# A change to a kernel

A Trainium2 kernel in raw Bass. Each change is traced through the code before it is run; then its result is given, and at the end why.

## The inputs

From the reference program:

~~~python
kernel_name = 'mk_xattn_ffn_d1_seqx_r4_57d4df'
~~~

The reference program's inputs, by name, type and shape:

~~~text
x: float32 [16, 112, 256]
ctx_1024: float32 [16, 375, 256]
mask_BxS2_ik0: int32 [16, 375]
L0_xattn_Wq: float32 [256, 256]
L0_xattn_bq: float32 [256]
L0_xattn_Wk: float32 [256, 256]
L0_xattn_bk: float32 [256]
L0_xattn_Wv: float32 [256, 256]
L0_xattn_bv: float32 [256]
L0_xattn_Wo: float32 [256, 256]
L0_xattn_bo: float32 [256]
L0_ffn_router_w: float32 [256, 8]
L0_ffn_w1: float32 [8, 256, 512]
L0_ffn_w2: float32 [8, 512, 256]
~~~

## The kernel

This version passes the check below. Parts that the changes do not touch are left out, as marked.

~~~python
from contextlib import ExitStack
import concourse.bass as bass
from concourse import mybir
F32 = mybir.dt.float32
F32R = mybir.dt.float32r
I32 = mybir.dt.int32
ALU = mybir.AluOpType
ACT = mybir.ActivationFunctionType
AX = mybir.AxisListType
P = 128
B, S, D = 16, 112, 256
C = 375
CP = C + 1
H, DK = 16, 16
E, F = 8, 512
KD = D // P
KF = F // P
KT = 3
CT = C // KT
PAIRS = H // 2
QUADS = H // 4
T = B * S
NT = T // P
GB = 4
NG = B // GB
SG = GB * S
TG = 2 * P
NTG = T // TG
TOP = 2
STEPS = T * TOP // TG + E - 1
LOOP_STEPS = (STEPS - 5) // 2
NEG = -1.0e9
NEG_HI = -1000079360.0
NEG_LO = NEG - NEG_HI
LN_EPS = 1e-5
GATE_EPS = 1e-9
PARTS = 3
HALF = H // 2
R_MASK, R_MAX, ROWS = 96, 98, 100
RINGS = 3
VC = 32
MAGIC = 0x5f3759df
BK_ST, BK_MAX, BK_KV, BK_OUT = 0, 3, 5, 7
BK_AT = BK_MAX + 1
BK_T, BK_LT, BK_L, BK_RANK, BK_Y = 6, 5, 4, 6, 4
N_FILLS = 8
class Batch:
    def __init__(self, i, off):
        self.i, self.off = i, off
        self.par, self.turn, self.n = off % 2, i + off // 2, 2 * i + off
        self.ring, self.lap = off % RINGS, off // RINGS
    def after(self, k):
        return Batch(self.i, self.off + k)
def xattn_moe_kernel(nc, x_rows, x_tiles, ctx_t, mask, wq_t, wk_t, wv_t, wo_t, bq, bk, bv, bo,
                     router_w, w1, w2, out):
    ctx = ExitStack()
    with ctx:
        def sem(name):
            return ctx.enter_context(nc.semaphore(name))
        base = (nc.sbuf_base + 63) // 64 * 64
        cursor = {"at": base, "top": base}
        def sb(name, shape, dt=F32):
            size = 4
            for n in shape[1:]:
                size *= n
            off = cursor["at"]
            cursor["at"] += (size + 63) // 64 * 64
            cursor["top"] = max(cursor["top"], cursor["at"])
            return nc.alloc_sbuf_tensor_at(name, shape, dt, offset=off)
        ident = sb("ident", [P, P])
        th = sb("attn_t_hi", [P, KD, T], F32R)
        tl = sb("attn_t_lo", [P, KD, T], F32R)
        wh = sb("attn_w_hi", [P, 4, KD, D], F32R)
        wl = sb("attn_w_lo", [P, 4, KD, D], F32R)
        rw_raw = sb("router_raw", [P, KD, E])
        rwh = sb("router_hi", [P, KD, E], F32R)
# ... lines 77 to 94 left out
        def expert_buffers(p):
            return (sb(f"w1_hi{p}", [P, KD, F], F32R), sb(f"w1_lo{p}", [P, KD, F], F32R),
                    sb(f"w2_hi{p}", [P, KF, D], F32R), sb(f"w2_lo{p}", [P, KF, D], F32R))
# ... lines 98 to 100 left out
        attn_start = cursor["at"]
        c_raw = [sb(f"ctx_raw{p}", [P, KD, CP]) for p in range(2)]
        ch = [sb(f"ctx_hi{p}", [P, KD, CP], F32R) for p in range(2)]
        cl = [sb(f"ctx_lo{p}", [P, KD, CP], F32R) for p in range(2)]
        keep = [sb(f"keep{p}", [P, CP]) for p in range(2)]
        kf = sb("k_f32", [P, KD, CP])
        kh = sb("k_hi", [P, KD, CP], F32R)
        kl = sb("k_lo", [P, KD, CP], F32R)
        ks = [sb(f"k_stack{p}", [P, HALF, CP], F32R) for p in range(RINGS - 1)]
        qs = [sb(f"q_stack{p}", [P, HALF, 2 * S], F32R) for p in range(RINGS - 1)]
        vx = [sb(f"v_wide{p}", [CT, KT, H, VC]) for p in range(2)]
        pf_at = cursor["at"]
        pf = [sb(f"probs{p}", [CT, KT, 4 * S]) for p in range(2)]
        pf_end, cursor["at"] = cursor["at"], pf_at
        m_all = sb("mask_all", [B, CP], I32)
        keep_all = sb("keep_all", [B, CP])
        m_rows = sb("mask_rows", [B, 4, CP], F32R)
        masked = sb("masked", [B, CP])
        assert cursor["at"] <= pf_end, "the masks lie where the probabilities come"
        cursor["at"] = pf_end
# ... lines 121 to 130 left out
        queries_end, cursor["at"] = cursor["at"], xr_at
        ks.append(sb(f"k_stack{RINGS - 1}", [P, HALF, CP], F32R))
        qs.append(sb(f"q_stack{RINGS - 1}", [P, HALF, 2 * S], F32R))
        assert cursor["at"] <= xr_at + 4 * (B * D + KD * SG), "the last ring lies where x and the first q_hi were"
        cursor["at"] = queries_end
        cursor["at"] = attn_start
        x2 = sb("x2", [P, NT, D])
        assert cursor["at"] <= attn_start + 6 * KD * CP * 4, "x2 lies where the context's parts were"
        hf = [sb(f"h_f32{p}", [P, KF, TG]) for p in range(2)]
        hh = [sb(f"h_hi{p}", [P, KF, TG], F32R) for p in range(2)]
# ... lines 141 to 177 left out
        ps = ctx.enter_context(nc.psum_tensor("ps", [P, 8, 512], F32))
        mask_scratch = nc.dram_tensor("mask_scratch", [B, 4, CP], F32).ap()
        keep_scratch = nc.dram_tensor("keep_scratch", [B, CP], F32).ap()
        q_scratch = nc.dram_tensor("q_scratch", [KD, PARTS, P, T], F32).ap()
        sorted_x = nc.dram_tensor("sorted_x", [STEPS * TG, D], F32).ap()
        sorted_y = nc.dram_tensor("sorted_y", [STEPS * TG, D], F32).ap()
# ... lines 184 to 197 left out
        mask_in, mask_pad, masked_set, mask_rows_ready, mask_written = (sem(n) for n in (
            "mask_in", "mask_pad", "masked_set", "mask_rows_ready", "mask_written"))
        kproj_done, kf_ready, kh_ready, kl_ready = (sem(n) for n in (
            "kproj_done", "kf_ready", "kh_ready", "kl_ready"))
        vproj_done, vx_ready = (sem(n) for n in (
            "vproj_done", "vx_ready"))
# ... lines 204 to 239 left out
        def early(b, n):
            return isinstance(b.n, int) and b.n < n
        def has(b):
            return not isinstance(b.n, int) or 0 <= b.n < B
        def is_step(t):
            return not isinstance(t.n, int) or 0 <= t.n < STEPS
        def block_rows(rows_of, t):
            return rows_of[bass.ds(TG * t.n, TG), :].rearrange("(n p) d -> p n d", p=P)
        @block.sync
        def _(sp):
            def load_ctx(b):
                if not early(b, 2):
                    sp.wait_ge(ch_ready, b.n - 1)
                    sp.wait_ge(cl_ready, b.n - 1)
                for k in range(KD):
                    sp.dma_start(c_raw[b.par][:, k, 0:C], ctx_t[k, :, bass.ds(b.n, 1), :]
                                 .rearrange("p a n -> p (a n)")).then_inc(ctx_in[b.par], 16)
            def load_keep(b):
                if not early(b, 2):
                    sp.wait_ge(kf_ready, KD * (b.n - 1))
                sp.dma_start(keep[b.par][:, :], keep_scratch[bass.ds(b.n, 1), :].to_broadcast([P, CP]))\
                    .then_inc(keep_in[b.par], 16)
            def stack_queries(b):
# ... lines 263 to 271 left out
                sp.dma_start(ks[b.ring][R_MASK:ROWS, :, :].bitcast(F32),
                             mask_scratch[b.n:b.n + 1, :, :].rearrange("a p n -> p a n")
                             .to_broadcast([4, HALF, CP])).then_inc(q_stacked[b.ring], 16)
            def stack_keys(b):
                for c, src in enumerate((kh, kh, kl)):
                    if c != 1:
                        sp.wait_ge((kh_ready, kl_ready)[c // 2], b.n + 1)
                    for a in range(2):
                        row = DK * (PARTS * a + c)
                        sp.dma_start(ks[b.ring][row:row + DK, :, :].bitcast(F32), src[:, a, :].bitcast(F32))\
                            .then_inc(k_stacked[b.ring], 16)
            def stack_max(b):
                for r in range(2):
                    sp.wait_ge(mx_ready, 2 * b.n + r + 1)
                    sp.dma_start(qs[b.ring][R_MAX + r:R_MAX + r + 1, :, :].bitcast(F32)
                                 .rearrange("p q (a n) -> p (q a) n", a=2), mx[:, r, :].bitcast(F32))\
                        .then_inc(mx_stacked[b.ring], 16)
            def turn(b):
                if has(b.after(2)):
                    stack_queries(b.after(2))
                    stack_keys(b.after(2))
                if has(b.after(4)):
                    load_ctx(b.after(4))
                    load_keep(b.after(4))
                if has(b.after(1)):
                    stack_max(b.after(1))
            first = Batch(0, 0)
            def load_rows(group, done):
                sp.dma_start(xr[:, group, :], x_rows[group].rearrange("b s d -> s b d")).then_inc(done, 16)
            def load_weight(n, w):
                sp.dma_start(wraw[n], w.rearrange("k p n -> p k n")).then_inc(aw_in[n], 16)
            def write_queries(g):
                sp.wait_ge(qh_ready, g + 1)
                sp.wait_ge(ql_ready, g + 1)
                for c, src in enumerate((qh, ql, qh)):
                    for t in range(KD):
                        sp.dma_start(q_scratch[t, c, :, SG * g:SG * g + SG],
                                     src[g % 2][:, t, :].bitcast(F32)).then_inc(q_written[g % 2], 16)
# ... lines 310 to 358 left out
            def table(t):
                return slice(t.n, t.n + 1) if isinstance(t.n, int) else bass.ds(t.n, 1)
            def load_w(t, part, w, low_ready, arrived):
                e = sp.value_load(expert_of[0:1, table(t)], min_val=0, max_val=E - 1)
                if not early(t, 2):
                    sp.wait_ge(low_ready, t.n - 1)
                sp.dma_start(w_raw[t.par][part][:, :, :], w[bass.ds(e, 1), :, :, :].rearrange("a k p n -> p (a k) n"))\
                    .then_inc(arrived[t.par], 16)
            def load_w1(t):
                load_w(t, 0, w1, w1l_ready, w1_in)
            def load_w2(t):
                load_w(t, 1, w2, w2l_ready, w2_in)
            def load_block(t):
                if not early(t, 2):
                    sp.wait_ge(rt_done, t.n - 1)
                sp.dma_start(rows[t.par][:, :, :], block_rows(sorted_x, t))\
                    .then_inc(rows_in[t.par], 16)
            def step(t):
                if is_step(t.after(2)):
                    load_w1(t.after(2))
                    load_block(t.after(2))
                if is_step(t.after(1)):
                    load_w2(t.after(1))
# ... lines 382 to 401 left out
        def _(pool):
            pool.memset(m_all[:, C:CP], 0).then_inc(mask_pad, 1)
            for p in range(2):
                last = pool.memset(c_raw[p][:, :, C:CP], 0.0)
            last.then_inc(zeros_set, 1)
            pool.memset(eps_c[:, :], LN_EPS)
# ... lines 408 to 412 left out
            def ctx_low(b):
                pool.wait_ge(ch_ready, b.n + 1)
                pool.tensor_tensor(cl[b.par][:, :, :], c_raw[b.par][:, :, :], ch[b.par][:, :, :].bitcast(F32),
                                   ALU.subtract).then_inc(cl_ready, 1)
            def key_low(b):
                pool.wait_ge(kh_ready, b.n + 1)
                if not early(b, 1):
                    before = b.after(-1)
                    pool.wait_ge(k_stacked[before.ring], 96 * (before.lap + 1))
                pool.tensor_tensor(kl[:, :, :], kf[:, :, :], kh[:, :, :].bitcast(F32), ALU.subtract)\
                    .then_inc(kl_ready, 1)
# ... lines 424 to 433 left out
            def query_low(g):
                pool.wait_ge(qh_ready, g + 1)
                if g >= 2:
                    pool.wait_ge(q_written[g % 2], 96)
                pool.tensor_tensor(ql[g % 2][:, :, :], qf[:, :, :], qh[g % 2][:, :, :].bitcast(F32), ALU.subtract)\
                    .then_inc(ql_ready, 1)
            fills = [(qs[0][0:R_MASK, :, :], 0.0), (qs[0][R_MASK:ROWS, :, :], 1.0), (vx[0][:, :, :, DK:VC], 1.0),
                     (qs[1][0:R_MASK, :, :], 0.0), (qs[1][R_MASK:ROWS, :, :], 1.0), (vx[1][:, :, :, DK:VC], 1.0),
                     (qs[2][0:R_MASK, :, :], 0.0), (qs[2][R_MASK:ROWS, :, :], 1.0)]
            assert len(fills) == N_FILLS
            def fill(numbers):
                for n in numbers:
                    what, value = fills[n]
                    pool.memset(what.bitcast(F32), value).then_inc(filled, 1)
                    pool.wait_ge(filled, n + 1)
# ... lines 449 to 467 left out
            def turn(b):
                if has(b.after(2)):
                    key_low(b.after(2))
                if has(b.after(3)):
                    ctx_low(b.after(3))
# ... lines 473 to 496 left out
            def split_low(t, raw, high, low, ready, done):
                pool.wait_ge(ready, t.n + 1)
                pool.tensor_tensor(low[t.par][:, :, :], raw[:, :, :], high[t.par][:, :, :].bitcast(F32),
                                   ALU.subtract).then_inc(done, 1)
            def step(t):
                after = t.after(1)
                if is_step(after):
                    split_low(after, w_raw[after.par][0], w1h, w1l, w1h_ready, w1l_ready)
                if is_step(t):
                    split_low(t, w_raw[t.par][1], w2h, w2l, w2h_ready, w2l_ready)
# ... lines 507 to 521 left out
        def _(act):
            def attn_weight(n):
                act.wait_ge(aw_in[n], 16)
                act.copy(wh[:, n, :, :], wraw[n]).then_inc(wh_ready, 1)
            def ctx_high(b):
                act.wait_ge(ctx_in[b.par], 32 * (b.turn + 1))
                if early(b, 2):
                    act.wait_ge(zeros_set, 1)
                else:
                    act.wait_ge(vproj_done, 2 * (b.n - 1))
                act.copy(ch[b.par][:, :, :], c_raw[b.par][:, :, :]).then_inc(ch_ready, 1)
            def key_high(b):
                act.wait_ge(kf_ready, 2 * (b.n + 1))
                if not early(b, 1):
                    before = b.after(-1)
                    act.wait_ge(k_stacked[before.ring], 96 * (before.lap + 1))
                act.copy(kh[:, :, :], kf[:, :, :]).then_inc(kh_ready, 1)
            def values(b, last):
                v = vx[b.par][:, :, :, 0:DK]
                if not last:
                    if not early(b, 2):
                        act.wait_ge(pv_done, QUADS * (b.n - 1))
                    act.wait_ge(vproj_done, 2 * b.n + 1)
                    act.copy(v[:, 0:2, :, :], ps[0:CT, BK_KV, :].rearrange("p (k h d) -> p k h d", k=2, h=H))\
                        .then_inc(vx_ready, 1)
                else:
                    act.wait_ge(vproj_done, 2 * b.n + 2)
                    act.copy(v[:, 2, :, :], ps[0:CT, BK_KV + 1, 0:D].rearrange("p (h d) -> p h d", h=H))\
                        .then_inc(vx_ready, 1)
            def attn_high(b):
                act.wait_ge(at_done, b.n + 1)
                for k in range(KD):
                    act.activation(th[:, k, S * b.n:S * (b.n + 1)], ps[:, BK_AT, S * k:S * (k + 1)], ACT.Identity,
                                   bias=bv_c[:, k:k + 1]).then_inc(th_ready, 1)
            def exps(b, j):
                act.wait_ge(st_done, QUADS * b.n + j + 1)
                if not (early(b, 1) and j < 2):
                    act.wait_ge(pv_done, QUADS * b.n + j - 1)
                act.activation(pf[j % 2][:, :, :], ps[0:CT, BK_ST:BK_ST + KT, 0:4 * S], ACT.Exp).then_inc(pf_ready, 1)
            def out_copy(b):
                act.wait_ge(pv_done, QUADS * (b.n + 1))
                if not early(b, 1):
                    act.wait_ge(ott_done, b.n)
                act.copy(ot[:, :], ps[:, BK_OUT, 0:QUADS * S]).then_inc(ot_ready, 1)
            def x_std(g):
                act.wait_ge(mom_ready, GB * (g + 1))
                if g == 0:
                    act.wait_ge(ident_set, 1)
                cols = slice(GB * g, GB * (g + 1))
                act.activation(std[0:S, cols], moments[0:S, cols, 1], ACT.Sqrt, bias=eps_c[0:S, :])\
                    .then_inc(std_ready, 1)
            def x_high(g):
                act.wait_ge(xt_done, g + 1)
                if g >= 2:
                    act.wait_ge(qproj_done, 2 * (g - 1))
                act.copy(xh[g % 2][:, :, :], ps[:, 0:2, 0:SG]).then_inc(xh_ready, 1)
            def q_high(g):
                act.wait_ge(qf_ready, 2 * (g + 1))
                if g >= 2:
                    act.wait_ge(q_written[g % 2], 96)
                act.copy(qh[g % 2][:, :, :], qf[:, :, :]).then_inc(qh_ready, 1)
            first = Batch(0, 0)
            second = first.after(1)
            attn_weight(0)
            ctx_high(first)
            act.wait_ge(bias_in, 48)
            x_std(0)
            attn_weight(1)
            x_high(0)
            key_high(first)
            x_std(1)
            ctx_high(second)
            attn_weight(2)
            q_high(0)
            x_high(1)
            values(first, False)
            values(first, True)
            x_std(2)
            key_high(second)
            q_high(1)
            x_high(2)
            x_std(3)
            q_high(2)
            x_high(3)
            ctx_high(first.after(2))
            q_high(3)
            key_high(first.after(2))
            attn_weight(3)
            act.wait_ge(rw_in, 16)
            act.copy(rwh[:, :, :], rw_raw[:, :, :]).then_inc(rw_ready, 1)
            def turn(b):
                after, before = b.after(1), b.after(-1)
                if has(b.after(2)) and b.n:
                    key_high(b.after(2))
                if has(b):
                    exps(b, 0)
                if has(after):
                    values(after, False)
                if has(before):
                    out_copy(before)
                if has(b):
                    exps(b, 1)
                if has(after):
                    values(after, True)
                if has(b.after(3)):
                    ctx_high(b.after(3))
                if has(b):
                    exps(b, 2)
                if has(before):
                    attn_high(before)
                if has(b):
                    exps(b, 3)
            for b in range(B + 1):
                turn(Batch(0, b))
            def flat_high(g):
                act.wait_ge(ft_done, g + 1)
                if g >= 2:
                    act.wait_ge(route_done, g - 1)
                act.copy(fh[g % 2][:, :, :], ps[:, BK_T + g % 2, :].rearrange("p (k n) -> p k n", k=KD))\
                    .then_inc(fh_ready, 1)
            def rows_high(t):
                act.wait_ge(rt_done, t.n + 1)
                if not early(t, 2):
                    act.wait_ge(h_done, t.n - 1)
                act.copy(fh[t.par][:, :, :], ps[:, BK_T + t.par, :].rearrange("p (k n) -> p k n", k=KD))\
                    .then_inc(rh_ready, 1)
            def w1_high(t):
                act.wait_ge(w1_in[t.par], 16 * (t.turn + 1))
                if not early(t, 2):
                    act.wait_ge(h_done, t.n - 1)
                act.copy(w1h[t.par][:, :, :], w_raw[t.par][0][:, :, :]).then_inc(w1h_ready, 1)
            def silu(t):
                act.wait_ge(h_done, t.n + 1)
                if not early(t, 2):
                    act.wait_ge(hl_ready, t.n - 1)
                    act.wait_ge(y_done, t.n - 1)
                src = ps[:, 2 * t.par:2 * t.par + 2, :].rearrange("p a (b n) -> p (a b) n", b=2)
                act.activation(hf[t.par][:, :, :], src, ACT.Silu).then_inc(hf_ready, 1)
                act.activation(hh[t.par][:, :, :], src, ACT.Silu).then_inc(hh_ready, 1)
            def write_block(t):
                act.wait_ge(y_copied, t.n + 1)
                act.dma_start(block_rows(sorted_y, t), yo[t.par][:, :, :]).then_inc(y_written[t.par], 16)
            def step(t):
                if is_step(t.after(1)):
                    w1_high(t.after(1))
                if is_step(t.after(-2)):
                    write_block(t.after(-2))
                if is_step(t.after(1)):
                    rows_high(t.after(1))
                if is_step(t):
                    silu(t)
            def copy_logits_t(g):
                act.wait_ge(route_done, g + 1)
                if g >= 2:
                    act.wait_ge(logits_done, g - 1)
                act.copy(logits_t[g % 2][:, :], ps[0:E, BK_LT, 0:TG]).then_inc(lt_ready, 1)
            for g in range(NTG):
                flat_high(g)
                if g >= 1:
                    copy_logits_t(g - 1)
            copy_logits_t(NTG - 1)
            act.wait_ge(shifted_ready, 1)
            act.activation(gates[2][:, :, :], gates[1][:, :, :], ACT.Exp).then_inc(gate_exp, 1)
# ... lines 685 to 692 left out
        def _(dve):
            def attn_weight_low(n):
                dve.wait_ge(wh_ready, n + 1)
                dve.tensor_tensor(wl[:, n, :, :], wraw[n], wh[:, n, :, :].bitcast(F32), ALU.subtract)\
                    .then_inc(wl_ready, 1)
            def keys(b, t):
                if t == 0:
                    dve.wait_ge(keep_in[b.par], 16 * (b.turn + 1))
                    if not early(b, 1):
                        dve.wait_ge(kl_ready, b.n)
                dve.wait_ge(kproj_done, 2 * b.n + t + 1)
                dve.scalar_tensor_tensor(out=kf[:, t, :], in0=ps[:, BK_KV + t, 0:CP], scalar=bk_c[:, t:t + 1],
                                         in1=keep[b.par][:, :], op0=ALU.add, op1=ALU.mult).then_inc(kf_ready, 1)
            def attn_low(b):
                dve.wait_ge(th_ready, KD * (b.n + 1))
                for k in range(KD):
                    col = slice(S * b.n, S * (b.n + 1))
                    dve.scalar_tensor_tensor(out=tl[:, k, col], in0=ps[:, BK_AT, S * k:S * (k + 1)],
                                             scalar=bv_c[:, k:k + 1], in1=th[:, k, col].bitcast(F32),
                                             op0=ALU.add, op1=ALU.subtract).then_inc(tl_ready, 1)
            def maxima(b, turns):
                for s in turns:
                    dve.wait_ge(smax_done, H * b.n + s + 1)
                    if s == 0 and not early(b, 1):
                        dve.wait_ge(maxt_done, b.n)
                    dve.tensor_reduce(neg_max[:, s:s + 1], ps[0:S, BK_MAX + s % 2, 0:CP], AX.X, ALU.max,
                                      negate=True).then_inc(max_read, 1)
            def max_rows(b):
                dve.wait_ge(maxt_done, b.n + 1)
                if not early(b, 1):
                    before = b.after(-1)
                    dve.wait_ge(mx_stacked[before.ring], 32 * (before.lap + 1))
                dve.tensor_copy(mx[:, 0, :], ps[0:H, BK_MAX, 0:S]).then_inc(mx_ready, 1)
                dve.wait_ge(mx_ready, 2 * b.n + 1)
                dve.tensor_tensor(mx[:, 1, :], ps[0:H, BK_MAX, 0:S], mx[:, 0, :].bitcast(F32), ALU.subtract)\
                    .then_inc(mx_ready, 1)
            def normalise(b):
                dve.wait_ge(ott_done, b.n + 1)
                o = ps[0:S, BK_KV + 1, :].rearrange("p (q a d) -> p q a d", q=HALF, a=2)
                r = rsum[:, :].rearrange("p (q a) -> p q a", a=2)
                dve.reciprocal(r, o[:, :, :, DK]).then_inc(rsum_ready, 1)
                dve.wait_ge(rsum_ready, b.n + 1)
                if not early(b, 1):
                    dve.wait_ge(at_done, b.n)
                dve.tensor_tensor(ah[:, :].rearrange("p (a q d) -> p q a d", a=2, q=HALF), o[:, :, :, 0:DK],
                                  rsum[:, :].rearrange("p (q a b) -> p q a b", a=2, b=1)
                                  .to_broadcast([S, HALF, 2, DK]), ALU.mult).then_inc(an_ready, 1)
# ... lines 740 to 744 left out
            def x_stats(g):
                dve.wait_ge(xr_rest_in if g else xr_first_in, 16)
                for b in range(GB * g, GB * (g + 1)):
                    dve.bn_stats(stats[0:S, b, :], xr[:, b, :]).then_inc(stats_ready, 1)
                for b in range(GB * g, GB * (g + 1)):
                    dve.wait_ge(stats_ready, b + 1)
                    dve.bn_aggr(moments[0:S, b, :], stats[0:S, b, :]).then_inc(mom_ready, 1)
            def normalise_x(g):
                dve.wait_ge(std_ready, g + 1)
                cols = slice(GB * g, GB * (g + 1))
                dve.reciprocal(rstd[0:S, cols], std[0:S, cols]).then_inc(rstd_ready, 1)
                dve.wait_ge(rstd_ready, g + 1)
                for b in range(GB * g, GB * (g + 1)):
                    dve.tensor_scalar(xr[:, b, :], xr[:, b, :], moments[0:S, b, 0:1], rstd[0:S, b:b + 1],
                                      ALU.subtract, ALU.mult).then_inc(xn_ready, 1)
            def x_low(g):
                dve.wait_ge(xh_ready, g + 1)
                dve.tensor_tensor(xl[g % 2][:, :, :], ps[:, 0:2, 0:SG], xh[g % 2][:, :, :].bitcast(F32),
                                  ALU.subtract).then_inc(xl_ready, 1)
            def queries(g):
                for t in range(KD):
                    dve.wait_ge(qproj_done, 2 * g + t + 1)
                    if g and t == 0:
                        dve.wait_ge(ql_ready, g)
                    dve.tensor_scalar(qf[:, t, :], ps[:, (2, BK_OUT)[t], 0:SG], bq_c[:, t:t + 1], DK ** -0.5,
                                      ALU.add, ALU.mult).then_inc(qf_ready, 1)
            second, third = first.after(1), first.after(2)
            attn_weight_low(0)
            x_stats(0)
            normalise_x(0)
            dve.wait_ge(bias_in, 48)
            keys(first, 0)
            keys(first, 1)
            attn_weight_low(1)
            x_low(0)
            x_stats(1)
            normalise_x(1)
            queries(0)
            attn_weight_low(2)
            x_low(1)
            x_stats(2)
            normalise_x(2)
            keys(second, 0)
            keys(second, 1)
            queries(1)
            x_low(2)
            maxima(first, range(0, 8))
            x_stats(3)
            normalise_x(3)
            queries(2)
            x_low(3)
            queries(3)
            maxima(first, range(8, H))
            max_rows(first)
            keys(third, 0)
            keys(third, 1)
            attn_weight_low(3)
            dve.wait_ge(rw_ready, 1)
            dve.tensor_tensor(rwl[:, :, :], rw_raw[:, :, :], rwh[:, :, :].bitcast(F32), ALU.subtract)\
                .then_inc(rw_ready, 1)
            def turn(b):
                after, before = b.after(1), b.after(-1)
                if has(after):
                    maxima(after, range(H))
                if has(before):
                    normalise(before)
                if has(after):
                    max_rows(after)
                if has(b.after(3)):
                    keys(b.after(3), 0)
                if has(before):
                    attn_low(before)
                if has(b.after(3)):
                    keys(b.after(3), 1)
            for b in range(B + 1):
                turn(Batch(0, b))
            n_steps = [0]
            def step(ins):
                n_steps[0] += 1
                ins.then_inc(chain_step, 1)
                dve.wait_ge(chain_step, n_steps[0])
            def residual(g):
                dve.wait_ge(oproj_done, g + 1)
                dve.wait_ge(xb_ready, g + 1)
                dve.tensor_tensor(x2[:, 2 * g:2 * g + 2, :], ps[:, g, :].rearrange("p (n d) -> p n d", n=2),
                                  x2[:, 2 * g:2 * g + 2, :], ALU.add).then_inc(resid_added, 1)
                if g >= 1:
                    row_stats(g - 1)
            def row_stats(g):
                dve.wait_ge(resid_added, g + 1)
                for n in (2 * g, 2 * g + 1):
                    last = dve.bn_stats(st2[:, n, :], x2[:, n, :])
                if g == NTG - 1:
                    step(last)
            def all_rstd():
                for n in range(NT):
                    last = dve.bn_aggr(mo2[:, n, :], st2[:, n, :])
                step(last)
                var, r, t, u = nw
                step(dve.tensor_scalar(var[:, :], mo2[:, :, 1], LN_EPS, None, ALU.add))
                step(dve.tensor_scalar(t[:, :].bitcast(I32), var[:, :].bitcast(I32), 1, None,
                                       ALU.logical_shift_right))
                step(dve.tensor_scalar(r[:, :].bitcast(I32), t[:, :].bitcast(I32), -1.0, float(MAGIC),
                                       ALU.mult, ALU.add))
                for _ in range(4):
                    step(dve.tensor_tensor(t[:, :], r[:, :], r[:, :], ALU.mult))
                    step(dve.scalar_tensor_tensor(out=u[:, :], in0=t[:, :], scalar=-0.5, in1=var[:, :],
                                                  op0=ALU.mult, op1=ALU.mult))
                    step(dve.scalar_tensor_tensor(out=r[:, :], in0=u[:, :], scalar=1.5, in1=r[:, :],
                                                  op0=ALU.add, op1=ALU.mult))
            def normalise_rows(g):
                for n in (2 * g, 2 * g + 1):
                    last = dve.tensor_scalar(xn2[:, n, :], x2[:, n, :], mo2[:, n, 0:1], nw[1][:, n:n + 1],
                                             ALU.subtract, ALU.mult)
                last.then_inc(xn2_ready, 1)
            def flat_low(g):
                dve.wait_ge(fh_ready, g + 1)
                dve.tensor_tensor(fl[g % 2][:, :, :], ps[:, BK_T + g % 2, :].rearrange("p (k n) -> p k n", k=KD),
                                  fh[g % 2][:, :, :].bitcast(F32), ALU.subtract).then_inc(fl_ready, 1)
            logits, shifted, expd, picked, rest, t0, t1, second, cw = gates
            c0, c1, c2, c3 = gcol
            def wide2(col):
                return col[:, :].rearrange("p (n a) -> p n a", a=1).to_broadcast([P, NT, E])
            def first_of(src, col, dst):
                step(dve.tensor_tensor(t0[:, :, :], src, wide2(col), ALU.is_equal))
                step(dve.tensor_tensor(t1[:, :, :], t0[:, :, :], pos[:, :, :], ALU.mult))
                step(dve.tensor_reduce(c1[:, :], t1[:, :, :], AX.X, ALU.max))
                step(dve.tensor_tensor(dst, t1[:, :, :], wide2(c1), ALU.is_equal))
            def find_first():
                dve.wait_ge(logits_done, NTG)
                dve.tensor_copy(logits[:, :, :], ps[:, BK_L, 0:NT * E].rearrange("p (n e) -> p n e", n=NT))\
                    .then_inc(logits_read, 1)
                dve.wait_ge(logits_read, 1)
                step(dve.tensor_reduce(c0[:, :], logits[:, :, :], AX.X, ALU.max))
                dve.tensor_tensor(shifted[:, :, :], logits[:, :, :], wide2(c0), ALU.subtract)\
                    .then_inc(shifted_ready, 1)
                first_of(logits[:, :, :], c0, picked[:, :, :])
            def find_second():
                step(dve.scalar_tensor_tensor(out=rest[:, :, :], in0=picked[:, :, :], scalar=-3.0e38,
                                              in1=logits[:, :, :], op0=ALU.mult, op1=ALU.add))
                step(dve.tensor_reduce(c2[:, :], rest[:, :, :], AX.X, ALU.max))
                first_of(rest[:, :, :], c2, second[:, :, :])
                dve.wait_ge(tri_set, 1)
                dve.tensor_tensor(both[:, 0:NT, :], picked[:, :, :], second[:, :, :], ALU.add)\
                    .then_inc(both_ready, 1)
                dve.wait_ge(both_ready, 1)
# ... lines 891 to 909 left out
            def plan_steps():
                step(dve.tensor_tensor(passed[:, :, :], block_end[0:1, :].rearrange("p (a e) -> p a e", a=1)
                                       .to_broadcast([1, STEPS, E]), step_no[:, :, :], ALU.is_le))
                step(dve.tensor_reduce(step_expert[:, :], passed[:, :, :], AX.X, ALU.add))
                step(dve.tensor_scalar(step_expert[:, :], step_expert[:, :], float(E - 1), None, ALU.min))
                dve.tensor_copy(expert_of[:, :], step_expert[:, :]).then_inc(table_ready, 1)
# ... lines 916 to 928 left out
            def rows_low(t):
                dve.wait_ge(rh_ready, t.n + 1)
                dve.tensor_tensor(fl[t.par][:, :, :], ps[:, BK_T + t.par, :].rearrange("p (k n) -> p k n", k=KD),
                                  fh[t.par][:, :, :].bitcast(F32), ALU.subtract).then_inc(rl_ready, 1)
            def w2_high(t):
                dve.wait_ge(w2_in[t.par], 16 * (t.turn + 1))
                if not early(t, 2):
                    dve.wait_ge(y_done, t.n - 1)
                dve.tensor_copy(w2h[t.par][:, :, :], w_raw[t.par][1][:, :, :]).then_inc(w2h_ready, 1)
            def h_low(t):
                dve.wait_ge(hh_ready, t.n + 1)
                dve.tensor_tensor(hl[t.par][:, :, :], hf[t.par][:, :, :], hh[t.par][:, :, :].bitcast(F32),
                                  ALU.subtract).then_inc(hl_ready, 1)
            def copy_y(t):
                dve.wait_ge(y_done, t.n + 1)
                if not early(t, 2):
                    dve.wait_ge(y_written[t.par], 16 * t.turn)
                dve.tensor_copy(yo[t.par][:, :, :], ps[:, BK_Y + t.par, :].rearrange("p (n d) -> p n d", n=2))\
                    .then_inc(y_copied, 1)
            def expert_step(t):
                if is_step(t.after(1)):
                    rows_low(t.after(1))
                if is_step(t):
                    h_low(t)
                if is_step(t.after(-1)):
                    copy_y(t.after(-1))
                if is_step(t.after(1)):
                    w2_high(t.after(1))
            for b in range(T // TG):
                dve.memset(block_start[:, :, b:b + 1], float(TG * b))
            for e in range(E):
                dve.memset(up_to[:, e, 0:e + 1], 1.0)
                if e + 1 < E:
                    dve.memset(up_to[:, e, e + 1:E], 0.0)
            for n in range(STEPS):
                last = dve.memset(step_no[:, n, :], float(n))
            last.then_inc(consts_set, 1)
            dve.wait_ge(consts_set, 1)
            dve.wait_ge(pads_set, 1)
            for padded_w, w in ((rph, rwh), (rpl, rwl)):
                dve.tensor_copy(padded_w[:, :, 0:E], w[:, :, :].bitcast(F32)).then_inc(padded, 1)
            for g in range(NTG):
                residual(g)
            row_stats(NTG - 1)
            all_rstd()
            normalise_rows(0)
            normalise_rows(1)
            for g in range(NTG):
                flat_low(g)
                if g + 2 < NTG:
                    normalise_rows(g + 2)
            find_first()
            find_second()
            place_rows()
            plan_steps()
            weigh()
            for n in range(-1, 3):
                expert_step(Batch(0, n))
            with dve.Fori(0, LOOP_STEPS) as i:
                for off in (3, 4):
                    expert_step(Batch(i, off))
            for n in range(3 + 2 * LOOP_STEPS, STEPS + 1):
                expert_step(Batch(0, n))
            for n in range(NT):
                dve.wait_ge(chosen_in[n], 16 * TOP)
                for c in range(TOP):
                    last = dve.scalar_tensor_tensor(out=x2[:, n, :], in0=chosen[c][:, n, :],
                                                    scalar=weight[c][:, n:n + 1], in1=x2[:, n, :],
                                                    op0=ALU.mult, op1=ALU.add)
                    if c + 1 < TOP:
                        step(last)
                last.then_inc(token_done, 1)
        @block.tensor
        def _(pe):
            def product(o, terms):
                for n, (lhs, rhs) in enumerate(terms):
                    last = pe.matmul(o, lhs, rhs, start=n == 0, stop=n == len(terms) - 1)
                return last
            def project_keys(b, t):
                if t == 0:
                    pe.wait_ge(ch_ready, b.n + 1)
                    pe.wait_ge(cl_ready, b.n + 1)
                    if early(b, 4):
                        if b.n:
                            pe.wait_ge(*{1: (vx_ready, 2), 2: (kf_ready, 4), 3: (vx_ready, 4)}[b.n])
                    else:
                        pe.wait_ge(vx_ready, 2 * (b.n - 1))
                elif not early(b, 4):
                    pe.wait_ge(an_ready, b.n - 3)
                m = slice(t * P, (t + 1) * P)
                product(ps[:, BK_KV + t, 0:CP],
                        [(w[:, 0, k, m], c[b.par][:, k, :]) for k in range(KD)
                         for w, c in ((wh, ch), (wl, ch), (wh, cl))]).then_inc(kproj_done, 1)
            def project_values(b, k3):
                if k3 == 0:
                    if early(b, 1):
                        pe.wait_ge(kf_ready, 2)
                    elif has(b.after(1)):
                        pe.wait_ge(kf_ready, 2 * (b.n + 2))
                    else:
                        pe.wait_ge(an_ready, b.n - 2)
                m = slice(k3 * CT, (k3 + 1) * CT)
                last = product(ps[0:CT, BK_KV + k3 // 2, D * (k3 % 2):D * (k3 % 2) + D],
                               [(c[b.par][:, k, m], w[:, 2, k, :]) for k in range(KD)
                                for w, c in ((wh, ch), (wh, cl), (wl, ch))])
                if k3 != 0:
                    last.then_inc(vproj_done, 1)
            def head_scores(b, turns):
                for s in turns:
                    if s == 0:
                        pe.wait_ge(q_stacked[b.ring], 48 * (b.lap + 1))
                        pe.wait_ge(k_stacked[b.ring], 96 * (b.lap + 1))
                    if s >= 2:
                        pe.wait_ge(max_read, H * b.n + s - 1)
                    elif s == 0 and not early(b, 1):
                        pe.wait_ge(mx_ready, 2 * b.n)
                    elif s == 1 and not early(b, 3):
                        pe.wait_ge(tl_ready, KD * (b.n - 2))
                    a, q = s % 2, s // 2
                    pe.matmul(ps[0:S, BK_MAX + a, 0:CP], qs[b.ring][0:R_MAX, q, S * a:S * (a + 1)],
                              ks[b.ring][0:R_MAX, q, :], start=True, stop=True).then_inc(smax_done, 1)
            def max_transpose(b):
                pe.wait_ge(max_read, H * (b.n + 1))
                pe.transpose(ps[0:H, BK_MAX, 0:S], neg_max[:, :], ident[0:S, 0:S]).then_inc(maxt_done, 1)
            def quad_scores(b, j):
                if j == 0:
                    pe.wait_ge(mx_stacked[b.ring], 32 * (b.lap + 1))
                if not (early(b, 1) and j < 1):
                    pe.wait_ge(pf_ready, QUADS * b.n + j)
                for k3 in range(KT):
                    for q in range(2):
                        last = pe.matmul(ps[0:CT, BK_ST + k3, 2 * S * q:2 * S * (q + 1)],
                                         ks[b.ring][0:ROWS, 2 * j + q, k3 * CT:(k3 + 1) * CT],
                                         qs[b.ring][0:ROWS, 2 * j + q, :], start=True, stop=True)
                last.then_inc(st_done, 1)
            def quad_outputs(b, j):
                pe.wait_ge(pf_ready, QUADS * b.n + j + 1)
                if j == 0:
                    pe.wait_ge(vx_ready, 2 * (b.n + 1))
                    if not early(b, 1):
                        pe.wait_ge(ot_ready, b.n)
                for k3 in range(KT):
                    for i in range(4):
                        last = pe.matmul(ps[VC * i:VC * (i + 1), BK_OUT, S * j:S * (j + 1)],
                                         vx[b.par][:, k3, 2 * j + i // 2 + HALF * (i % 2), :], pf[j % 2][:, k3, S * i:S * (i + 1)],
                                         start=k3 == 0, stop=k3 == KT - 1, tile_position=(0, VC * i))
                last.then_inc(pv_done, 1)
            def out_transpose(b):
                pe.wait_ge(ot_ready, b.n + 1)
                if has(b.after(2)):
                    pe.wait_ge(vx_ready, 2 * (b.n + 3))
                else:
                    pe.wait_ge(an_ready, b.n)
                for j in range(QUADS):
                    last = pe.transpose(ps[0:S, BK_KV + 1, P * j:P * (j + 1)], ot[:, S * j:S * (j + 1)], ident[:, :])
                last.then_inc(ott_done, 1)
            def attn_transpose(b):
                pe.wait_ge(an_ready, b.n + 1)
                if not has(b.after(2)):
                    pe.wait_ge(tl_ready, KD * b.n)
                for k in range(KD):
                    last = pe.transpose(ps[:, BK_AT, S * k:S * (k + 1)], ah[:, k * P:(k + 1) * P], ident[0:S, 0:S])
                last.then_inc(at_done, 1)
            def turn(b):
                after, before = b.after(1), b.after(-1)
                def heads(*numbers):
                    if has(after):
                        head_scores(after, numbers)
                def scores(j):
                    if has(b):
                        quad_scores(b, j)
                def outputs(of, j):
                    if has(of):
                        quad_outputs(of, j)
                def values(k3):
                    if has(after):
                        project_values(after, k3)
                heads(0, 1)
                values(0)
                heads(2)
                outputs(before, 2)
                heads(3, 4)
                scores(0)
                heads(5)
                values(1)
                heads(6)
                outputs(before, 3)
                heads(7, 8)
                scores(1)
                heads(9)
                values(2)
                heads(10)
                outputs(b, 0)
                heads(11, 12)
                scores(2)
                heads(13)
                if has(before):
                    out_transpose(before)
                heads(14, 15)
                outputs(b, 1)
                if has(after):
                    max_transpose(after)
                if has(b.after(3)):
                    project_keys(b.after(3), 0)
                if has(before):
                    attn_transpose(before)
                scores(3)
                if has(b.after(3)):
                    project_keys(b.after(3), 1)
            first = Batch(0, 0)
            def x_transpose(g):
                pe.wait_ge(xn_ready, GB * (g + 1))
                if g == 0:
                    pe.wait_ge(ident_set, 2)
                else:
                    pe.wait_ge(xl_ready, g)
                for k in range(KD):
                    for b in range(GB):
                        last = pe.transpose(ps[:, k, S * b:S * (b + 1)], xr[:, GB * g + b, k * P:(k + 1) * P],
                                            ident[0:S, 0:S])
                last.then_inc(xt_done, 1)
            def project_queries(g):
                pe.wait_ge(wl_ready, 2)
                pe.wait_ge(xl_ready, g + 1)
                for t in range(KD):
                    if g >= 1:
                        pe.wait_ge(qf_ready, 2 * g - 1 + t)
                    m = slice(t * P, (t + 1) * P)
                    product(ps[:, (2, BK_OUT)[t], 0:SG],
                            [(w[:, 1, k, m], x[g % 2][:, k, :]) for k in range(KD)
                             for w, x in ((wh, xh), (wl, xh), (wh, xl))]).then_inc(qproj_done, 1)
            pe.wait_ge(wl_ready, 1)
            for t in range(KD):
                project_keys(first, t)
            x_transpose(0)
            project_queries(0)
            x_transpose(1)
            pe.wait_ge(wl_ready, 3)
            for k3 in range(KT):
                project_values(first, k3)
            for t in range(KD):
                project_keys(first.after(1), t)
            project_queries(1)
            x_transpose(2)
            pe.wait_ge(filled, 6)
            head_scores(first, range(0, 8))
            project_queries(2)
            x_transpose(3)
            project_queries(3)
            head_scores(first, range(8, H))
            max_transpose(first)
            for t in range(KD):
                project_keys(first.after(2), t)
            pe.wait_ge(qf_ready, KD * NG)
            for b in range(B + 1):
                turn(Batch(0, b))
            def project_output(g):
                for a in range(2):
                    m = slice((2 * g + a) * P, (2 * g + a + 1) * P)
                    last = product(ps[:, g, D * a:D * (a + 1)],
                                   [(x[:, k, m], w[:, 3, k, :]) for k in range(KD)
                                    for x, w in ((th, wh), (th, wl), (tl, wh))])
                last.then_inc(oproj_done, 1)
            def flat_transpose(g):
                pe.wait_ge(xn2_ready, g + 1)
                if g >= 2:
# ... lines 1195 to 1200 left out
            def route(g):
                pe.wait_ge(fl_ready, g + 1)
                if g >= 1:
                    pe.wait_ge(lt_ready, g)
                product(ps[:, BK_LT, 0:TG],
                        [(w[:, k, :], f[g % 2][:, k, :]) for k in range(KD)
                         for w, f in ((rph, fh), (rpl, fh), (rph, fl))]).then_inc(route_done, 1)
            def logits_back(g):
                pe.wait_ge(lt_ready, g + 1)
                for a in range(2):
                    n = 2 * g + a
                    last = pe.transpose(ps[:, BK_L, E * n:E * (n + 1)], logits_t[g % 2][:, a * P:(a + 1) * P],
                                        ident[0:E, 0:E])
                last.then_inc(logits_done, 1)
            def rank():
# ... lines 1216 to 1218 left out
                pe.matmul(ps[:, BK_RANK, 0:wide], earlier[:, :], both[:, :, :].rearrange("p n e -> p (n e)"),
                          start=True, stop=False)
                for n in range(NT):
                    last = pe.matmul(ps[:, BK_RANK, (n + 1) * E:wide].rearrange("p (n e) -> p n e", e=E), ones[:, :],
# ... lines 1223 to 1233 left out
            def hidden(t):
                pe.wait_ge(rl_ready, t.n + 1)
                pe.wait_ge(w1l_ready, t.n + 1)
                if not early(t, 2):
                    pe.wait_ge(hh_ready, t.n - 1)
                for f in range(KF):
                    c = slice(f * P, (f + 1) * P)
                    last = product(ps[:, 2 * t.par + f // 2, TG * (f % 2):TG * (f % 2 + 1)],
                                   [(w[t.par][:, k, c], x[t.par][:, k, :]) for k in range(KD)
                                    for w, x in ((w1h, fh), (w1l, fh), (w1h, fl))])
                last.then_inc(h_done, 1)
            def expert_out(t):
# ... lines 1246 to 1249 left out
                for a in range(2):
                    m = slice(a * P, (a + 1) * P)
                    last = product(ps[:, BK_Y + t.par, D * a:D * (a + 1)],
                                   [(x[t.par][:, f, m], w[t.par][:, f, :]) for f in range(KF)
                                    for x, w in ((hh, w2h), (hh, w2l), (hl, w2h))])
                last.then_inc(y_done, 1)
            def step(t):
                if is_step(t):
                    hidden(t)
                if is_step(t.after(1)):
                    rows_transpose(t.after(1))
                if is_step(t.after(-1)):
                    expert_out(t.after(-1))
# ... lines 1263 to 1285 left out
def kernel(x, ctx_1024, mask_BxS2_ik0, L0_xattn_Wq, L0_xattn_bq, L0_xattn_Wk, L0_xattn_bk, L0_xattn_Wv,
# ... lines 1287 to 1290 left out
    def halves(w):
        return np.ascontiguousarray(np.asarray(w)).reshape(KD, P, -1)
    def by_dim(w):
        w = np.asarray(w)
        return np.ascontiguousarray(w.reshape(w.shape[0], KD, HALF, DK).swapaxes(2, 3)).reshape(w.shape)
    def columns(v):
        return np.ascontiguousarray(v.reshape(KD, P).T)
# ... lines 1298 to 1316 left out
    args = [nc.dram_tensor(n, a.shape, mybir.dt.from_np(a.dtype), kind="ExternalInput").ap()
            for n, a in arrays.items()]
    args.append(nc.dram_tensor("out", (NT, P, D), F32, kind="ExternalOutput").ap())
# ... lines 1320 to 1323 left out
~~~

## The check

Each version is built for the chip and then run in the instruction-level simulator with its race detector on. The run must end, and the outputs must be finite and agree with the reference within bounds. A version can fail by a data race, a semaphore race, a deadlock, NaN or inf, wrong values, a read of memory that it has not written, or a refusal by the build. The simulator fills memory that was never written with NaN and refuses most reads of bytes that still belong to an earlier tile.

## Change 1, to the kernel above

~~~diff
--- before.py
+++ after.py
@@ -613,18 +613,16 @@
                 after, before = b.after(1), b.after(-1)
                 if has(b.after(2)) and b.n:
                     key_high(b.after(2))
-                if has(b):
-                    exps(b, 0)
                 if has(after):
                     values(after, False)
+                    values(after, True)
+                if has(b.after(3)):
+                    ctx_high(b.after(3))
                 if has(before):
                     out_copy(before)
                 if has(b):
+                    exps(b, 0)
                     exps(b, 1)
-                if has(after):
-                    values(after, True)
-                if has(b.after(3)):
-                    ctx_high(b.after(3))
                 if has(b):
                     exps(b, 2)
                 if has(before):
@@ -805,10 +803,11 @@
             def turn(b):
                 after, before = b.after(1), b.after(-1)
                 if has(after):
-                    maxima(after, range(H))
+                    maxima(after, range(10))
                 if has(before):
                     normalise(before)
                 if has(after):
+                    maxima(after, range(10, H))
                     max_rows(after)
                 if has(b.after(3)):
                     keys(b.after(3), 0)
@@ -1000,12 +999,12 @@
                 last.then_inc(token_done, 1)
         @block.tensor
         def _(pe):
-            def product(o, terms):
+            def product(o, terms, first=True, final=True):
                 for n, (lhs, rhs) in enumerate(terms):
-                    last = pe.matmul(o, lhs, rhs, start=n == 0, stop=n == len(terms) - 1)
+                    last = pe.matmul(o, lhs, rhs, start=first and n == 0, stop=final and n == len(terms) - 1)
                 return last
-            def project_keys(b, t):
-                if t == 0:
+            def project_keys(b, t, parts=(0, 1)):
+                if t == 0 and 0 in parts:
                     pe.wait_ge(ch_ready, b.n + 1)
                     pe.wait_ge(cl_ready, b.n + 1)
                     if early(b, 4):
@@ -1013,12 +1012,15 @@
                             pe.wait_ge(*{1: (vx_ready, 2), 2: (kf_ready, 4), 3: (vx_ready, 4)}[b.n])
                     else:
                         pe.wait_ge(vx_ready, 2 * (b.n - 1))
-                elif not early(b, 4):
+                elif 0 in parts and not early(b, 4):
                     pe.wait_ge(an_ready, b.n - 3)
                 m = slice(t * P, (t + 1) * P)
-                product(ps[:, BK_KV + t, 0:CP],
-                        [(w[:, 0, k, m], c[b.par][:, k, :]) for k in range(KD)
-                         for w, c in ((wh, ch), (wl, ch), (wh, cl))]).then_inc(kproj_done, 1)
+                for k in parts:
+                    last = product(ps[:, BK_KV + t, 0:CP],
+                                   [(w[:, 0, k, m], c[b.par][:, k, :]) for w, c in ((wh, ch), (wl, ch), (wh, cl))],
+                                   first=k == 0, final=k == KD - 1)
+                if KD - 1 in parts:
+                    last.then_inc(kproj_done, 1)
             def project_values(b, k3):
                 if k3 == 0:
                     if early(b, 1):
@@ -1103,38 +1105,44 @@
                 def values(k3):
                     if has(after):
                         project_values(after, k3)
-                heads(0, 1)
+                def keys(t, part):
+                    if has(b.after(3)):
+                        project_keys(b.after(3), t, (part,))
+                heads(0)
                 values(0)
+                heads(1)
+                values(1)
                 heads(2)
+                values(2)
+                heads(3)
                 outputs(before, 2)
-                heads(3, 4)
+                heads(4)
+                outputs(before, 3)
+                heads(5)
                 scores(0)
-                heads(5)
-                values(1)
                 heads(6)
-                outputs(before, 3)
-                heads(7, 8)
+                if has(before):
+                    out_transpose(before)
+                heads(7)
+                keys(0, 0)
+                heads(8)
+                keys(0, 1)
+                heads(9)
                 scores(1)
-                heads(9)
-                values(2)
                 heads(10)
                 outputs(b, 0)
-                heads(11, 12)
+                heads(11)
+                keys(1, 0)
+                heads(12)
                 scores(2)
-                heads(13)
-                if has(before):
-                    out_transpose(before)
-                heads(14, 15)
+                heads(13, 14, 15)
                 outputs(b, 1)
                 if has(after):
                     max_transpose(after)
-                if has(b.after(3)):
-                    project_keys(b.after(3), 0)
                 if has(before):
                     attn_transpose(before)
+                keys(1, 1)
                 scores(3)
-                if has(b.after(3)):
-                    project_keys(b.after(3), 1)
             first = Batch(0, 0)
             def x_transpose(g):
                 pe.wait_ge(xn_ready, GB * (g + 1))
~~~

### Trace

1. The diff, in order.
- ACT `turn(b)`: the new order is key_high(b+2), values(b+1) False and True, ctx_high(b+3), out_copy(b-1), exps(b,0), (b,1), (b,2), attn_high(b-1), exps(b,3). It touches banks 0-2 and 4-7, `vx`, `ch`, `ot`, `pf`.
- DVE `turn(b)`: maxima(b+1) is split 0-9 / 10-15 around normalise(b-1). Banks 3, 4, 6; `max_read`, `an_ready`.
- `product` gains `first`, `final`.
- `project_keys` gains `parts`. Waits go with part 0, and `kproj_done` goes with part 1. Banks 5, 6.
- PE `turn(b)`: values(0..2) go after heads 0, 1, 2. Outputs(b-1,2/3) come after heads 3, 4. Scores(0) follows heads 5, out_transpose follows heads 6, keys(0,0) and (0,1) follow heads 7, 8, keys(1,0) follows heads 11, and keys(1,1) is before scores(3).

2. Does the split change the sums or counts? With parts (0, 1), the term order is k=0's three pairs, then k=1's, as before. `start` is true only for k=0, n=0, and `stop` only for k=1's last. `kproj_done` rises once per t, t=0 first. The prologue calls use the default and come out identical.

3. Can an open group lose its bits? By the Trainium skill's PSUM page, a start matmul clears bits of its whole bank in the written quadrants. Bank 5 is open from keys(0,0) to keys(0,1), and only head 8 (bank 3) lies between. Bank 6 is open from keys(1,0) to keys(1,1). Between them run head 12 (3), scores(2) (0-2), heads 13-15 (3, 4), outputs(b,1) (7), max_transpose (3) and attn_transpose (4). None is in bank 6, because out_transpose now ran before keys(1,0).

4. Bank 5 reuse. keys(b+3,0) waits `vx_ready, 2 * (b.n - 1)`, which is 2(b+2): ACT has read both parts of values(b+1). At b=0, batch 3 takes `(vx_ready, 4)`, the same number. The next writer, values(b+2,0), waits kf_ready 2(b+4), so DVE has read both key banks. Values 0 and 1 share the bank, but each group is complete before the next start, and ACT waits for `vproj_done` 2n+1, posted by k3=1.

5. Bank 6 reuse, middle turn b=5.
- values(6,2) follows kf_ready 16, so keys(7,1) has been read.
- out_transpose(4) waits vx_ready 2*(4+3)=14, so values(6,True) has been read.
- keys(8,1) part 0 waits an_ready 5, so normalise(4) has finished.
Turn 0: keys(3,1) has no wait of its own, but keys(3,0) earlier on PE waited vx_ready 4, and no out_transpose exists.
Turn 13: there are no keys; out_transpose(12) waits vx_ready 30.
Turn 14: values(15,0) waits an_ready 13, so normalise(12) is done. out_transpose(13) waits vx_ready 32.
Turns 15 and 16: out_transpose waits an_ready 14, then 15. Every hand-over is held.

6. Does DVE's split form a cycle? normalise(b-1) needs ott_done b. PE reaches out_transpose after head 6, which needs max_read through turn 4, and after scores(0). Head s needs turns through s-2, so heads 7-11 need turns up to 9, all before normalise. keys(1,0) waits an_ready b; normalise sits just behind maxima 9, whose head is issued already. Head 12 needs turn 10, which DVE reads after normalise; head 10 is issued. normalise's at_done b-1 is from the previous turn. It runs through.

7. ACT against PE. values(b+1,False) waits pv_done 4b: outputs(b-1,3) comes after head 4 and needs pf_ready 4b from exps(b-1,3) in the previous ACT turn. values True needs vproj_done 2b+4, posted after head 2. ctx_high(b+3) needs the same 2(b+2). out_copy needs pv_done 4b and ott_done b-1. None needs scores(b,0). out_transpose then gets ot_ready b. scores(1) needs pf_ready 4b+1: exps(b,0) follows out_copy, whose inputs PE issued before. exps(b,1) needs pv_done 4b; exps(b,2) needs pv_done 4b+1, from outputs(b,0), before scores(2). attn_high needs at_done b, before scores(3). exps(b,3) needs pv_done 4b+2, from outputs(b,1). No cycle.

8. Could the earlier ctx_high(b+3) starve? Its load is in sync `turn(b-1)`, after stack_keys(b+1) and before stack_max(b). Those need kh_ready and kl_ready b+2, from ACT and Pool turn b-1, and ch_ready b+2 from ACT turn b-2. Nothing there asks for an exponential of batch b. keys(0,0) also needs cl_ready b+4: Pool's key_low(b+2) waits kh_ready b+3, first in ACT's turn, and k_stacked of b+1, which head 0 already needed. For b=0, load_ctx(3) lies in left-out sync prologue lines; its own waits are ch_ready 2 and cl_ready 2, both met by prologue work. `stack_queries` is partly left out, so its ring wait is not judged.

9. SBUF hazards. ctx_high(b+3) overwrites `ch` of b+1, with vproj_done 2(b+2) behind the last PE read. ctx_low follows through ch_ready. keys(b+3) part 1 reads `ch` late, and its overwriter ctx_high(b+5) waits vproj_done 2(b+4), later on PE. `vx` of b-1 is overwritten after pv_done 4b. `pf[0]` at exps(b,0) waits pv_done 4b-1, so outputs(b-1,2) has read it. `ot` is guarded by ott_done. `ah` is guarded by at_done. `neg_max` still waits maxt_done at s=0, and max_transpose waits max_read 16(b+2).

10. Banks 3, 4 and 7. Head 1 of b+1 still waits tl_ready 2(b-1), though values(0) now precedes it; values(0)'s kf_ready wait concerns DVE's previous turn, which PE's previous turn already fed. attn_transpose(b-1) writes bank 4 after max_transpose waited for all maxima; in turns 15 and 16 it waits tl_ready 28 and 30. outputs(b,0) overwrites bank 7 only after ot_ready b. Scores(j) rewrites banks 0-2 only after pf_ready 4b+j. These orders all rest on semaphores.

11. Semaphores with DMA increments (ctx_in, k_stacked, mx_stacked, q_written) keep their waits and issuers. A second ctx_in increment of one parity still waits ch_ready, posted after the ACT wait, so the lap counts stay unambiguous. No shape, allocation or operand changes.

12. Weighing: no fault was found in printed lines. The riskiest access is keys(b+3,1) part 0 opening bank 6 mid-turn, closed by `pe.wait_ge(an_ready, b.n - 3)` with out_transpose already issued. The next riskiest is the normalise placement, closed by heads 7-11 needing only maxima 0-9. The forecast is a pass, with a small residue for unseen prologue lines.

Verdict before the run: it passes the check (chance of passing: 91 in 100).

### Result

The version passed the check. It also gave the right result on a Trainium2 chip.

## Why change 1 passed

A near version deadlocked:

~~~text
DeadlockException: Deadlock detected!
simulate(): machine quiescent with 14 timeline(s) still parked — deadlock:
  Core 0: PE waits for ACT, ACT waits for PE.
  The program has branches, so an instruction said to be still to come may never run.
  Core 0: PE is stuck at I-3503 (EventSemaphore, just before kernel.py:1005): ch_ready (Sem130) is 3 and must be >= 4. ACT I-1309 (TensorCopy, kernel.py:532) would add 1, but comes 2 instructions after I-1306, where ACT is stuck; 12 more instructions would add to it.
  Core 0: ACT is stuck at I-1306 (Activation, kernel.py:560): st_d
~~~

From that version to this one:

~~~diff
--- before.py
+++ after.py
@@ -616,13 +616,12 @@
                 if has(after):
                     values(after, False)
+                    values(after, True)
+                if has(b.after(3)):
+                    ctx_high(b.after(3))
                 if has(before):
                     out_copy(before)
-                if has(after):
-                    values(after, True)
                 if has(b):
                     exps(b, 0)
                     exps(b, 1)
-                if has(b.after(3)):
-                    ctx_high(b.after(3))
                 if has(b):
                     exps(b, 2)
@@ -1113,29 +1112,29 @@
                 values(0)
                 heads(1)
+                values(1)
+                heads(2)
+                values(2)
+                heads(3)
                 outputs(before, 2)
-                heads(2)
-                values(1)
-                heads(3)
+                heads(4)
                 outputs(before, 3)
-                heads(4)
-                values(2)
                 heads(5)
                 scores(0)
-                heads(6, 7)
+                heads(6)
                 if has(before):
                     out_transpose(before)
+                heads(7)
+                keys(0, 0)
                 heads(8)
-                keys(0, 0)
+                keys(0, 1)
                 heads(9)
-                keys(0, 1)
+                scores(1)
                 heads(10)
-                scores(1)
+                outputs(b, 0)
                 heads(11)
-                outputs(b, 0)
+                keys(1, 0)
                 heads(12)
-                keys(1, 0)
-                heads(13)
                 scores(2)
-                heads(14, 15)
+                heads(13, 14, 15)
                 outputs(b, 1)
                 if has(after):
~~~

The tightest place is `keys(0, 0)`, which now stands ahead of `scores(1)` on PE. Its first part waits `pe.wait_ge(ch_ready, b.n + 1)`, which for batch b+3 is b+4. `exps(b, 1)` on ACT waits `st_done` 4b+2, which `scores(1)` posts. So `ctx_high(b.after(3))` must be ahead of `exps(b, 1)` on ACT.

This version has it there, right after `values(after, True)`. Its own wait is `vproj_done` 2(b+2), posted by `values(2)` after head 2, well before `keys(0, 0)`.

In the near version, ACT ran `exps(b, 0)`, `exps(b, 1)` and only then `ctx_high`, while PE ran `keys(0, 0)` before `scores(1)`. The message fits turn 0: PE needs `ch_ready` 4 and sees 3, and the increment I-1309 lies behind the Activation I-1306. That Activation is `exps(0, 1)` waiting for `st_done` 2: the message is cut off before the number, but PE has already issued `scores(0)`, and `exps(b, 1)` is the one that stands directly ahead of `ctx_high` on ACT.

In the kernel before the change, `ctx_high` also followed `exps(b, 1)`, but `project_keys(b.after(3), 0)` came after `scores(2)`, so no cycle arose. The rule comes from the code: each in-order stream must issue a semaphore's producer before any wait that depends on its consumer.

The trace in hindsight. The forecast was right, and step 7 with step 8 decided it. Step 7 gives `ctx_high(b+3)` the wait 2(b+2), posted before `scores(b,0)`, and step 8 finds that nothing feeding it asks for an exponential of batch b. That closes the near version's cycle, though step 12 ranks bank 6 and normalise as riskier. Step 8 rests partly on left-out sync prologue lines and on `stack_queries`; the pass settles both for this program. The chip run also gave the right result.

To carry over. When part of a product is moved earlier on PE, list its producer on the other engine and check that nothing queued ahead of that producer waits for PE work now placed after the moved part.
